# First full kernel for the macaron block: top-1 expert FFN, latent attention with rotary keys, and the FFN again, on five engines with hand-placed semaphores

A Trainium2 kernel in raw Bass, reviewed for correctness before it was run.

## The reference

~~~python
import numpy as np
import jax
import jax.numpy as jnp
def _softmax(x, axis=-1):
    return jax.nn.softmax(x, axis=axis)
def _gelu(x):
    return jax.nn.gelu(x, approximate=True)
def _silu(x):
    return jax.nn.silu(x)
def _sigmoid(x):
    return jax.nn.sigmoid(x)
def _layernorm(x, axis=-1, eps=1e-05):
    m = jnp.mean(x, axis=axis, keepdims=True)
    v = jnp.var(x, axis=axis, keepdims=True)
    return (x - m) / jnp.sqrt(v + eps)
def _scatter_add(tgt, idx, src, axis=0):
    return tgt.at[idx].add(src)
def _segment_sum(src, seg, n):
    return jax.ops.segment_sum(src, seg, n)
kernel_name = 'mk_macaron_d1_jaxref_r4_68d7b1'
def setup_inputs(seed: int=0):
    np.random.seed(seed)
    _w = jnp.asarray
    def _L0_attn_setup():
        import jax, jax.numpy as jnp
        import numpy as np
        import math
        D_MODEL, D_C, D_R, NH = (256, 128, 32, 16)
        HD = D_MODEL // NH
        B, T = (2, 512)
        def _rope_tables(T, d_R):
            inv_freq = 1.0 / 10000.0 ** (jnp.arange(0, d_R, 2, dtype=jnp.float32) / d_R)
            t = jnp.arange(T, dtype=jnp.float32)
            freqs = jnp.outer(t, inv_freq)
            return (jnp.cos(freqs), jnp.sin(freqs))
        def _rotary_apply(x, cos, sin):
            d = x.shape[-1]
            x1, x2 = (x[..., :d // 2], x[..., d // 2:])
            return jnp.concatenate([x1 * cos - x2 * sin, x2 * cos + x1 * sin], axis=-1)
        key = jax.random.key(seed)
        ks = jax.random.split(key, 8)
        s = lambda fan_in: 1.0 / math.sqrt(fan_in)
        return {'x': jax.random.normal(ks[0], (B, T, D_MODEL), jnp.float32), 'W_kv_down': jax.random.normal(ks[1], (D_MODEL, D_C), jnp.float32) * s(D_MODEL), 'W_k_up': jax.random.normal(ks[2], (D_C, D_MODEL), jnp.float32) * s(D_C), 'W_v_up': jax.random.normal(ks[3], (D_C, D_MODEL), jnp.float32) * s(D_C), 'W_q': jax.random.normal(ks[4], (D_MODEL, D_MODEL), jnp.float32) * s(D_MODEL), 'W_q_rope': jax.random.normal(ks[5], (D_MODEL, D_R), jnp.float32) * s(D_MODEL), 'W_k_rope': jax.random.normal(ks[6], (D_C, D_R), jnp.float32) * s(D_C), 'W_o': jax.random.normal(ks[7], (D_MODEL, D_MODEL), jnp.float32) * s(D_MODEL)}
    _L0_attn_in = _L0_attn_setup()
    def _L0_ffn_setup():
        import jax, jax.numpy as jnp
        import numpy as np
        B, S, D, E = (4, 1024, 256, 8)
        key = jax.random.key(seed)
        k1, k2, k3, k4, k5 = jax.random.split(key, 5)
        scale = 1.0 / np.sqrt(D)
        return {'x': jax.random.normal(k1, (B, S, D), dtype=jnp.float32), 'Wg': jax.random.normal(k2, (D, D), dtype=jnp.float32) * scale, 'bg': jnp.zeros((D,), dtype=jnp.float32), 'We': jax.random.normal(k3, (E, D, D), dtype=jnp.float32) * scale, 'be': jnp.zeros((E, D), dtype=jnp.float32)}
    _L0_ffn_in = _L0_ffn_setup()
    _d = {'L0_attn_x': _L0_attn_in['x'], 'L0_attn_W_kv_down': _L0_attn_in['W_kv_down'], 'L0_attn_W_k_up': _L0_attn_in['W_k_up'], 'L0_attn_W_v_up': _L0_attn_in['W_v_up'], 'L0_attn_W_q': _L0_attn_in['W_q'], 'L0_attn_W_q_rope': _L0_attn_in['W_q_rope'], 'L0_attn_W_k_rope': _L0_attn_in['W_k_rope'], 'L0_attn_W_o': _L0_attn_in['W_o'], 'L0_ffn_Wg': _L0_ffn_in['Wg'], 'L0_ffn_bg': _L0_ffn_in['bg'], 'L0_ffn_We': _L0_ffn_in['We'], 'L0_ffn_be': _L0_ffn_in['be']}
    _x0 = _d['L0_attn_x']
    _d['L0_attn_x'] = jax.random.normal(jax.random.fold_in(jax.random.key(seed), 1), (16, 512, 256), dtype=_x0.dtype)
    del _x0
    return _d
def reference(L0_attn_x, L0_attn_W_kv_down, L0_attn_W_k_up, L0_attn_W_v_up, L0_attn_W_q, L0_attn_W_q_rope, L0_attn_W_k_rope, L0_attn_W_o, L0_ffn_Wg, L0_ffn_bg, L0_ffn_We, L0_ffn_be):
    def _L0_attn_ref(x, W_kv_down, W_k_up, W_v_up, W_q, W_q_rope, W_k_rope, W_o):
        import jax, jax.numpy as jnp
        import numpy as np
        import math
        D_MODEL, D_C, D_R, NH = (256, 128, 32, 16)
        HD = D_MODEL // NH
        B, T = (2, 512)
        def _rope_tables(T, d_R):
            inv_freq = 1.0 / 10000.0 ** (jnp.arange(0, d_R, 2, dtype=jnp.float32) / d_R)
            t = jnp.arange(T, dtype=jnp.float32)
            freqs = jnp.outer(t, inv_freq)
            return (jnp.cos(freqs), jnp.sin(freqs))
        def _rotary_apply(x, cos, sin):
            d = x.shape[-1]
            x1, x2 = (x[..., :d // 2], x[..., d // 2:])
            return jnp.concatenate([x1 * cos - x2 * sin, x2 * cos + x1 * sin], axis=-1)
        Bb, Tt, _ = x.shape
        cos, sin = _rope_tables(Tt, D_R)
        cos = cos[None]
        sin = sin[None]
        c_kv = x @ W_kv_down
        k_rope = _rotary_apply(c_kv @ W_k_rope, cos, sin)
        k = (c_kv @ W_k_up).reshape(Bb, Tt, NH, HD)
        v = (c_kv @ W_v_up).reshape(Bb, Tt, NH, HD)
        q = (x @ W_q).reshape(Bb, Tt, NH, HD)
        q_rope = _rotary_apply(x @ W_q_rope, cos, sin)
        scale = math.sqrt(HD + D_R)
        scores = jnp.einsum('bqhd,bkhd->bhqk', q, k)
        scores = scores + jnp.einsum('bqr,bkr->bqk', q_rope, k_rope)[:, None]
        scores = scores / scale
        causal = jnp.triu(jnp.ones((Tt, Tt), dtype=bool), k=1)
        scores = jnp.where(causal[None, None], -jnp.inf, scores)
        w = jax.nn.softmax(scores, axis=-1)
        attn = jnp.einsum('bhqk,bkhd->bqhd', w, v).reshape(Bb, Tt, D_MODEL)
        return attn @ W_o
    def _L0_ffn_ref(x, Wg, bg, We, be):
        import jax, jax.numpy as jnp
        import numpy as np
        B, S, D, E = (4, 1024, 256, 8)
        probs = jax.nn.softmax(x @ Wg + bg, axis=-1)
        idx = jnp.argmax(probs, axis=-1)
        p = jnp.take_along_axis(probs, idx[..., None], axis=-1)[..., 0]
        e_idx = idx % We.shape[0]
        h = jax.nn.relu(jnp.einsum('bsd,edf->besf', x, We) + be[None, :, None, :])
        onehot = jax.nn.one_hot(e_idx, We.shape[0], dtype=x.dtype)
        out = jnp.einsum('besf,bse->bsf', h, onehot) * p[..., None]
        return out
    x = L0_attn_x
    x = x + 0.5 * _L0_ffn_ref(_layernorm(x, axis=-1), L0_ffn_Wg, L0_ffn_bg, L0_ffn_We, L0_ffn_be)
    x = x + _L0_attn_ref(_layernorm(x, axis=-1), L0_attn_W_kv_down, L0_attn_W_k_up, L0_attn_W_v_up, L0_attn_W_q, L0_attn_W_q_rope, L0_attn_W_k_rope, L0_attn_W_o)
    x = x + 0.5 * _L0_ffn_ref(_layernorm(x, axis=-1), L0_ffn_Wg, L0_ffn_bg, L0_ffn_We, L0_ffn_be)
    return x
_drawn_inputs = setup_inputs
def setup_inputs(seed=0):
    import zlib
    import numpy as np
    out = dict(_drawn_inputs(seed))
    spreads = {'L0_ffn_bg': (0.0, 0.8), 'L0_ffn_be': (0.0, 0.8)}
    factors = {}
    for name, (base, spread) in spreads.items():
        noise = np.random.default_rng([zlib.crc32(name.encode()), seed]).standard_normal(out[name].shape)
        drawn = base * np.exp(spread * noise) if base else spread * noise
        out[name] = jnp.asarray(drawn.astype(out[name].dtype))
    for name, factor in factors.items():
        out[name] = (out[name] * factor).astype(out[name].dtype)
    return out
~~~

## The kernel

A first version; none has passed the check yet.

The kernel runs the block as three phases that pass `x1` and `x2` through DRAM. Each FFN phase normalises a 128-token tile, finds the top gate logit, evaluates all eight experts and sums them with a one-hot weight. The attention phase pipelines 16 batches: a float16 pass finds row maxima, which enter the float32 score matmul as an extra contraction row. Columns of ones in `v` give the softmax sums, and projections for batch b+1 are slotted between the heads of batch b.

~~~python
from contextlib import ExitStack
import concourse.bass as bass
from concourse import mybir
from concourse.alu_op_type import AluOpType as ALU
F32 = mybir.dt.float32
F16 = mybir.dt.float16
BF16 = mybir.dt.bfloat16
U32 = mybir.dt.uint32
ACT = mybir.ActivationFunctionType
AX_X = mybir.AxisListType.X
P = 128
D = 256
DC = D // P
C = 128
R = 32
NH = 16
HD = D // NH
T = 512
TT = T // P
E = 8
EPS = 1e-5
MASKED = -1e30
GH = 4
NG = NH // GH
KC = 96
ROW_MAX = R + HD
SCALE = float(HD + R) ** -0.5
def ffn_phase(nc, name, psum, const, x_in, x_out, Wg, bg, We, be):
    tiles = x_in.shape[0] // P
    xv = x_in.rearrange("(t p) d -> t p d", p=P)
    ov = x_out.rearrange("(t p) d -> t p d", p=P)
    EB = 2
    NB = E // EB
    ctx = ExitStack()
    with ctx:
        def sb(n, shape, dt=F32):
            return ctx.enter_context(nc.sbuf_tensor(f"{name}_{n}", shape, dt))
        def sem(n):
            return ctx.enter_context(nc.semaphore(f"{name}_{n}"))
        wg = sb("wg", [P, DC, D])
        we = sb("we", [P, DC, E * D])
        bgb = sb("bgb", [P, D])
        beb = sb("beb", [P, E * D])
        x = sb("x", [P, 2, D])
        stats = sb("stats", [P, 6])
        mv = sb("mv", [P, 2])
        veps = sb("veps", [P, 1])
        power = sb("power", [P, 1])
        rstd = sb("rstd", [P, 1])
        xn = sb("xn", [P, D])
        xT = sb("xT", [P, DC, P])
        logits = sb("logits", [P, D])
        top = sb("top", [P, 8])
        top_at = sb("top_at", [P, 8], U32)
        expert_i = sb("expert_i", [P, 1], U32)
        expert = sb("expert", [P, 1])
        ids = sb("ids", [P, E])
        ntop = sb("ntop", [P, 1])
        junk = sb("junk", [P, D])
        esum = sb("esum", [P, 1])
        prob = sb("prob", [P, 1])
        weight = sb("weight", [P, E])
        pre = sb("pre", [P, 2, EB * D])
        acc = sb("acc", [P, 2, D])
        y = sb("y", [P, 2, D])
        xT_ps, gate_ps = psum[0], psum[1]
        ex_ps = psum[2:2 + NB]
        w_loaded = sem("w_loaded")
        x_loaded = [sem("x_loaded0"), sem("x_loaded1")]
        ids_ready = sem("ids_ready")
        ln_stats = sem("ln_stats")
        ln_aggr = sem("ln_aggr")
        var_eps = sem("var_eps")
        ln_rstd = sem("ln_rstd")
        xn_ready = sem("xn_ready")
        xT_ps_ready = sem("xT_ps_ready")
        xT_ready = sem("xT_ready")
        gate_ready = sem("gate_ready")
        experts_ready = sem("experts_ready")
        logits_ready = sem("logits_ready")
        dve_step = sem("dve_step")
        top_ready = sem("top_ready")
        esum_ready = sem("esum_ready")
        weight_ready = sem("weight_ready")
        pre_ready = sem("pre_ready")
        acc_step = sem("acc_step")
        y_ready = sem("y_ready")
        y_stored = [sem("y_stored0"), sem("y_stored1")]
        DVE_STEPS = 8
        with nc.Block() as block:
            @block.sync
            def _(sp):
                sp.dma_start(wg[:], Wg.rearrange("(c p) f -> p c f", p=P)).then_inc(w_loaded, 16)
                sp.dma_start(bgb[:], bg.partition_broadcast(P)).then_inc(w_loaded, 16)
                for c in range(DC):
                    sp.dma_start(we[:, c, :].rearrange("p (e f) -> p e f", e=E),
                                 We[:, c * P:(c + 1) * P, :].rearrange("e p f -> p e f")).then_inc(w_loaded, 16)
                sp.dma_start(beb[:], be.rearrange("e f -> (e f)").partition_broadcast(P)).then_inc(w_loaded, 16)
                for k in range(2):
                    sp.dma_start(x[:, k, :], xv[k]).then_inc(x_loaded[k], 16)
                with sp.Fori(0, tiles // 2) as i:
                    for k in range(2):
                        sp.wait_ge(y_ready, 2 * i + k + 1)
                        sp.nop(nofuse=True)
                        sp.dma_start(ov[2 * i + k], y[:, k, :]).then_inc(y_stored[k], 16)
                        if True:
                            sp.dma_start(x[:, k, :], xv[(2 * i + k + 2) % tiles]).then_inc(x_loaded[k], 16)
                for k in range(2):
                    sp.wait_ge(y_stored[k], 16 * (tiles // 2))
                    sp.nop(nofuse=True)
                    sp.wait_ge(x_loaded[k], 16 * (tiles // 2 + 1))
                    sp.nop(nofuse=True)
            @block.gpsimd
            def _(pool):
                nc.gpsimd.iota(ids[:], [[1, E]], base=0, channel_multiplier=0,
                               allow_small_or_imprecise_dtypes=True).then_inc(ids_ready, 1)
                nc.gpsimd.memset(power[:], -0.5).then_inc(var_eps, 1)
                with pool.Fori(0, tiles) as i:
                    pool.wait_ge(ln_aggr, i + 1)
                    pool.nop(nofuse=True)
                    nc.gpsimd.tensor_scalar(veps[:], mv[:, 1:2], EPS, None, ALU.add).then_inc(var_eps, 1)
                    pool.wait_ge(var_eps, i + 2)
                    nc.gpsimd.tensor_tensor(rstd[:], veps[:], power[:], ALU.pow).then_inc(ln_rstd, 1)
            @block.scalar
            def _(act):
                with act.Fori(0, tiles // 2) as i:
                    for k in range(2):
                        n = 2 * i + k
                        act.wait_ge(xT_ps_ready, n + 1)
                        nc.scalar.activation(xT[:], xT_ps[:, 0:DC * P].rearrange("p (c t) -> p c t", c=DC),
                                             ACT.Copy).then_inc(xT_ready, 1)
                        act.wait_ge(top_ready, n + 1)
                        nc.scalar.activation(junk[:], logits[:], ACT.Exp, bias=ntop[:, 0:1],
                                             accum_out=esum[:]).then_inc(esum_ready, 1)
            @block.vector
            def _(dve):
                dve.wait_ge(w_loaded, 16 * 5)
                dve.wait_ge(ids_ready, 1)
                with dve.Fori(0, tiles // 2) as i:
                    for k in range(2):
                        n = 2 * i + k
                        dve.wait_ge(x_loaded[k], 16 * (i + 1))
                        nc.vector.bn_stats(stats[:], x[:, k, :]).then_inc(ln_stats, 1)
                        dve.wait_ge(ln_stats, n + 1)
                        dve.nop(nofuse=True)
                        nc.vector.bn_aggr(mv[:], stats[:]).then_inc(ln_aggr, 1)
                        dve.wait_ge(ln_rstd, n + 1)
                        nc.vector.tensor_scalar(xn[:], x[:, k, :], mv[:, 0:1], rstd[:, 0:1],
                                                ALU.subtract, ALU.mult).then_inc(xn_ready, 1)
                        dve.wait_ge(gate_ready, n + 1)
                        nc.vector.tensor_tensor(logits[:], gate_ps[:, 0:D], bgb[:], ALU.add).then_inc(logits_ready, 1)
                        step = DVE_STEPS * n
                        dve.wait_ge(logits_ready, n + 1)
                        dve.nop(nofuse=True)
                        nc.vector.max(top[:], logits[:]).then_inc(dve_step, 1)
                        dve.wait_ge(dve_step, step + 1)
                        nc.vector.tensor_scalar(ntop[:], top[:, 0:1], -1.0, None, ALU.mult).then_inc(top_ready, 1)
                        nc.vector.max_index(top_at[:], top[:], logits[:]).then_inc(dve_step, 1)
                        dve.wait_ge(dve_step, step + 2)
                        nc.vector.tensor_scalar(expert_i[:], top_at[:, 0:1], E - 1, None, ALU.bitwise_and).then_inc(dve_step, 1)
                        dve.wait_ge(dve_step, step + 3)
                        nc.vector.tensor_copy(expert[:], expert_i[:]).then_inc(dve_step, 1)
                        dve.wait_ge(esum_ready, n + 1)
                        nc.vector.reciprocal(prob[:], esum[:]).then_inc(dve_step, 1)
                        dve.wait_ge(dve_step, step + 5)
                        nc.vector.tensor_scalar(prob[:], prob[:], 0.5, None, ALU.mult).then_inc(dve_step, 1)
                        dve.wait_ge(dve_step, step + 6)
                        nc.vector.tensor_scalar(weight[:], ids[:], expert[:, 0:1], prob[:, 0:1],
                                                ALU.is_equal, ALU.mult).then_inc(dve_step, 1)
                        dve.wait_ge(dve_step, step + 7)
                        nc.vector.tensor_copy(acc[:, 0, :], x[:, k, :]).then_inc(dve_step, 1)
                        dve.wait_ge(dve_step, step + 8)
                        a = 0
                        for b in range(NB):
                            dve.wait_ge(experts_ready, NB * n + b + 1)
                            nc.vector.tensor_tensor(pre[:, 0, :], ex_ps[b][:], beb[:, b * EB * D:(b + 1) * EB * D],
                                                    ALU.add).then_inc(pre_ready, 1)
                            dve.wait_ge(pre_ready, 2 * (NB * n + b) + 1)
                            nc.vector.tensor_scalar(pre[:, 1, :], pre[:, 0, :], 0.0, None, ALU.max).then_inc(pre_ready, 1)
                            dve.wait_ge(pre_ready, 2 * (NB * n + b) + 2)
                            for h in range(EB):
                                e = EB * b + h
                                last = e == E - 1
                                if last and True:
                                    dve.wait_ge(y_stored[k], 16 * i)
                                ins = nc.vector.scalar_tensor_tensor(
                                    y[:, k, :] if last else acc[:, 1 - a, :], pre[:, 1, h * D:(h + 1) * D],
                                    weight[:, e:e + 1], acc[:, a, :], ALU.mult, ALU.add)
                                if last:
                                    ins.then_inc(y_ready, 1)
                                else:
                                    ins.then_inc(acc_step, 1)
                                    dve.wait_ge(acc_step, (E - 1) * n + e + 1)
                                a = 1 - a
            @block.tensor
            def _(pe):
                pe.wait_ge(w_loaded, 16 * 5)
                with pe.Fori(0, tiles) as n:
                    pe.wait_ge(xn_ready, n + 1)
                    for c in range(DC):
                        last = nc.tensor.transpose(xT_ps[:, c * P:(c + 1) * P], xn[:, c * P:(c + 1) * P], const["ident"][:])
                    last.then_inc(xT_ps_ready, 1)
                    pe.wait_ge(xT_ready, n + 1)
                    pe.wait_ge(logits_ready, n)
                    for c in range(DC):
                        last = nc.tensor.matmul(gate_ps[:, 0:D], xT[:, c, :], wg[:, c, :], start=c == 0, stop=c == DC - 1)
                    last.then_inc(gate_ready, 1)
                    for b in range(NB):
                        pe.wait_ge(y_ready, n)
                        for c in range(DC):
                            last = nc.tensor.matmul(ex_ps[b][:], xT[:, c, :], we[:, c, b * EB * D:(b + 1) * EB * D],
                                                    start=c == 0, stop=c == DC - 1)
                        last.then_inc(experts_ready, 1)
def attention_phase(nc, psum, const, x_in, x_out, W, rope_table, scratch):
    NB = x_in.shape[0] // T
    xv = x_in.rearrange("(b t p) d -> b p t d", p=P, t=TT)
    ov = x_out.rearrange("(b t p) d -> b p t d", p=P, t=TT)
    ctx = ExitStack()
    with ctx:
        def sb(n, shape, dt=F32):
            return ctx.enter_context(nc.sbuf_tensor(f"at_{n}", shape, dt))
        def sem(n):
            return ctx.enter_context(nc.semaphore(f"at_{n}"))
        w_down = sb("w_down", [P, DC, C])
        w_q = sb("w_q", [P, DC, D])
        w_qr = sb("w_qr", [P, DC, 2 * R])
        w_ku = sb("w_ku", [P, D])
        w_kr = sb("w_kr", [P, 2 * R])
        w_vu = sb("w_vu", [P, D])
        w_o = sb("w_o", [P, NG, D])
        rope = sb("rope", [2 * R, T])
        maskq = sb("maskq", [P, P], BF16)
        maskk = sb("maskk", [P, P], BF16)
        x = sb("x", [P, TT, D])
        stats = sb("stats", [P, TT, 6])
        mv = sb("mv", [P, TT, 2])
        veps = sb("veps", [P, TT])
        power = sb("power", [P, TT])
        rstd = sb("rstd", [P, TT])
        xn = sb("xn", [P, TT, D])
        xT = sb("xT", [P, DC, T])
        ckvT = sb("ckvT", [P, T])
        qc = sb("qc", [P, DC, T])
        kc = sb("kc", [P, DC, T])
        qc16 = sb("qc16", [P, DC, T], F16)
        kc16 = sb("kc16", [P, DC, T], F16)
        turned = sb("turned", [R, 2, T])
        rot = sb("rot", [R, 2, T])
        rot16 = sb("rot16", [R, 2, T], F16)
        v = sb("v", [P, TT, NH, 2 * HD])
        qs = sb("qs", [KC, NH, T])
        ks = sb("ks", [KC, NH, T])
        qs16 = sb("qs16", [KC, NH, T], F16)
        ks16 = sb("ks16", [KC, NH, T], F16)
        nmax = sb("nmax", [P, GH, TT])
        nmaxT = sb("nmaxT", [GH * TT, P])
        K_OFF = [0, T, T + 3 * P + P, T + 3 * P]
        K_N = [T - P * j for j in range(TT)]
        probs = sb("probs", [P, 2, GH, sum(K_N)])
        sums = sb("sums", [P, T])
        o_n = sb("o_n", [P, NG, T])
        res = sb("res", [P, TT, D])
        SC = psum[0:3]
        MX = psum[3:5]
        O = psum[5]
        PJ = psum[6:8]
        w_loaded = sem("w_loaded")
        zeroed = sem("zeroed")
        masks_made = sem("masks_made")
        stacks_set = sem("stacks_set")
        x_loaded = sem("x_loaded")
        res_loaded = sem("res_loaded")
        ln_stats = sem("ln_stats")
        ln_aggr = sem("ln_aggr")
        var_eps = sem("var_eps")
        ln_rstd = sem("ln_rstd")
        xn_ready = sem("xn_ready")
        pj_ready = [sem("pj_ready0"), sem("pj_ready1")]
        pj_free = [sem("pj_free0"), sem("pj_free1")]
        rot_step = sem("rot_step")
        rot_ready = sem("rot_ready")
        half_ready = sem("half_ready")
        scratch_written = sem("scratch_written")
        stack_loaded = [sem(f"stack_loaded{g}") for g in range(NG)]
        mx_ready = sem("mx_ready")
        mx_free = sem("mx_free")
        nmax_written = sem("nmax_written")
        nmax_loaded = [sem(f"nmax_loaded{g}") for g in range(NG)]
        sc_ready = sem("sc_ready")
        probs_ready = sem("probs_ready")
        o_ready = sem("o_ready")
        o_free = sem("o_free")
        norm_step = sem("norm_step")
        y_stored = sem("y_stored")
        N_SC = 3 * NH
        N_MX = 12 * NG
        N_O = NG + 2
        N_PJ = (6, 5)
        def pj(b, u):
            return u % 2, N_PJ[u % 2] * b + u // 2
        def wait_out(eng, b, u):
            bank, before = pj(b, u)
            eng.wait_ge(pj_free[bank], before + 1)
        with nc.Block() as block:
            @block.sync
            def _(sp):
                w = 0
                for dst, src in ((w_down[:], W["kv_down"].rearrange("(c p) n -> p c n", p=P)),
                                 (w_q[:], W["q"].rearrange("(c p) n -> p c n", p=P)),
                                 (w_qr[:, :, 0:R], W["q_rope"].rearrange("(c p) n -> p c n", p=P)),
                                 (w_qr[:, :, R:R + R // 2], W["q_rope"].rearrange("(c p) n -> p c n", p=P)[:, :, R // 2:R]),
                                 (w_qr[:, :, R + R // 2:2 * R], W["q_rope"].rearrange("(c p) n -> p c n", p=P)[:, :, 0:R // 2]),
                                 (w_ku[:], W["k_up"]), (w_vu[:], W["v_up"]),
                                 (w_kr[:, 0:R], W["k_rope"]),
                                 (w_kr[:, R:R + R // 2], W["k_rope"][:, R // 2:R]),
                                 (w_kr[:, R + R // 2:2 * R], W["k_rope"][:, 0:R // 2]),
                                 (rope[:], rope_table)):
                    sp.dma_start(dst, src).then_inc(w_loaded, 16)
                    w += 16
                sp.wait_ge(zeroed, 1)
                sp.nop(nofuse=True)
                sp.wait_ge(stacks_set, 1)
                sp.nop(nofuse=True)
                for h in range(NH):
                    hq, g = h % GH, h // GH
                    sp.dma_start(w_o[32 * hq:32 * hq + HD, g, :], W["o"][h * HD:(h + 1) * HD, :]).then_inc(w_loaded, 16)
                def load_x(b):
                    sp.dma_start(x[:], xv[b]).then_inc(x_loaded, 16)
                def write_scratch(b):
                    for u in (3, 4, 6, 7):
                        wait_out(sp, b, u)
                        sp.nop(nofuse=True)
                    sp.dma_start(scratch["q"][b].rearrange("(c p) n -> p c n", p=P), qc[:]).then_inc(scratch_written, 16)
                    sp.dma_start(scratch["k"][b].rearrange("(c p) n -> p c n", p=P), kc[:]).then_inc(scratch_written, 16)
                    sp.wait_ge(half_ready, 4 * b + 4)
                    sp.nop(nofuse=True)
                    sp.dma_start(scratch["q16"][b].rearrange("(c p) n -> p c n", p=P), qc16[:]).then_inc(scratch_written, 16)
                    sp.dma_start(scratch["k16"][b].rearrange("(c p) n -> p c n", p=P), kc16[:]).then_inc(scratch_written, 16)
                def load_stack(b, g, first):
                    if g == 0:
                        sp.wait_ge(scratch_written, 64 * (b + 1))
                        sp.nop(nofuse=True)
                        sp.wait_ge(half_ready, 4 * b + 4)
                        sp.nop(nofuse=True)
                    if not first:
                        sp.wait_ge(sc_ready, N_SC * (b - 1) + 3 * GH * (g + 1))
                        sp.nop(nofuse=True)
                    slots = slice(g * GH, (g + 1) * GH)
                    for k, (dst, key, r) in enumerate(((qs, "q", rot[:, 0, :]), (ks, "k", rot[:, 1, :]),
                                                       (qs16, "q16", rot16[:, 0, :]), (ks16, "k16", rot16[:, 1, :]))):
                        sp.dma_start(dst[0:R, slots, :], r.unsqueeze(1).broadcast_to([R, GH, T])).then_inc(stack_loaded[g], 16)
                        src = scratch[key][b][g * GH * HD:(g + 1) * GH * HD, :].rearrange("(h r) n -> r h n", r=HD)
                        sp.dma_start(dst[R:R + HD, slots, :], src).then_inc(stack_loaded[g], 16)
                def load_max(b, g):
                    sp.wait_ge(mx_free, N_MX * b + 12 * (g + 1))
                    sp.nop(nofuse=True)
                    row = scratch["nmax"][b, g]
                    sp.dma_start(row.rearrange("(s q) -> s q", q=P), nmaxT[:]).then_inc(nmax_written, 16)
                    sp.wait_ge(nmax_written, 16 * (NG * b + g + 1))
                    sp.nop(nofuse=True)
                    sp.dma_start(qs[ROW_MAX:ROW_MAX + 1, g * GH:(g + 1) * GH, :],
                                 row.rearrange("(o h t) -> o h t", o=1, t=T)).then_inc(nmax_loaded[g], 16)
                def store(b):
                    sp.wait_ge(o_free, N_O * (b + 1))
                    sp.nop(nofuse=True)
                    sp.dma_start(ov[b], res[:]).then_inc(y_stored, 16)
                def body(b, first, last):
                    load_stack(b, 3, first)
                    if not last:
                        sp.wait_ge(xn_ready, b + 2)
                        sp.nop(nofuse=True)
                    if not first:
                        store(b - 1)
                        sp.wait_ge(y_stored, 16 * b)
                        sp.nop(nofuse=True)
                    sp.dma_start(res[:], xv[b]).then_inc(res_loaded, 16)
                    load_max(b, 2)
                    if not last:
                        write_scratch(b + 1)
                        sp.dma_start(x[:], xv[(b + 2) % NB]).then_inc(x_loaded, 16)
                        load_stack(b + 1, 0, False)
                    load_max(b, 3)
                    if not last:
                        load_stack(b + 1, 1, False)
                        load_max(b + 1, 0)
                        load_stack(b + 1, 2, False)
                        load_max(b + 1, 1)
                load_x(0)
                write_scratch(0)
                sp.wait_ge(xn_ready, 1)
                sp.nop(nofuse=True)
                load_x(1)
                for g in range(3):
                    load_stack(0, g, True)
                load_max(0, 0)
                load_max(0, 1)
                body(0, True, False)
                with sp.Fori(1, NB - 1) as b:
                    body(b, False, False)
                body(NB - 1, False, True)
                store(NB - 1)
                sp.wait_ge(y_stored, 16 * NB)
                sp.nop(nofuse=True)
                sp.wait_ge(x_loaded, 16 * (NB + 1))
                sp.nop(nofuse=True)
            @block.gpsimd
            def _(pool):
                nc.gpsimd.memset(power[:], -0.5).then_inc(var_eps, 1)
                nc.gpsimd.memset(w_o[:], 0.0)
                nc.gpsimd.memset(qs16[:], 0.0)
                nc.gpsimd.memset(ks16[:], 0.0)
                nc.gpsimd.memset(v[:], 1.0)
                nc.gpsimd.memset(maskq[:], 0.0)
                nc.gpsimd.memset(maskk[:], 0.0).then_inc(zeroed, 1)
                pool.wait_ge(zeroed, 1)
                nc.gpsimd.affine_select(out=maskq[:], in_=maskq[:], compare_op=ALU.is_ge, fill=MASKED,
                                        base=0, pattern=[[-1, P]], channel_multiplier=1)
                nc.gpsimd.affine_select(out=maskk[:], in_=maskk[:], compare_op=ALU.is_ge, fill=MASKED,
                                        base=0, pattern=[[1, P]], channel_multiplier=-1).then_inc(masks_made, 1)
                def ln(b):
                    pool.wait_ge(ln_aggr, b + 1)
                    pool.nop(nofuse=True)
                    nc.gpsimd.tensor_scalar(veps[:], mv[:, :, 1], EPS, None, ALU.add).then_inc(var_eps, 1)
                    pool.wait_ge(var_eps, b + 2)
                    nc.gpsimd.tensor_tensor(rstd[:], veps[:], power[:], ALU.pow).then_inc(ln_rstd, 1)
                def halves(b, first):
                    if not first:
                        pool.wait_ge(scratch_written, 64 * b)
                        pool.wait_ge(stack_loaded[NG - 1], 128 * b)
                    pool.wait_ge(rot_ready, 2 * b + 1)
                    pool.nop(nofuse=True)
                    nc.gpsimd.tensor_copy(rot16[:, 0, :], rot[:, 0, :]).then_inc(half_ready, 1)
                    for u in (3, 4, 6, 7):
                        wait_out(pool, b, u)
                        pool.nop(nofuse=True)
                    nc.gpsimd.tensor_copy(qc16[:], qc[:]).then_inc(half_ready, 1)
                    nc.gpsimd.tensor_copy(kc16[:], kc[:]).then_inc(half_ready, 1)
                    pool.wait_ge(rot_ready, 2 * b + 2)
                    pool.nop(nofuse=True)
                    nc.gpsimd.tensor_copy(rot16[:, 1, :], rot[:, 1, :]).then_inc(half_ready, 1)
                ln(0)
                halves(0, True)
                with pool.Fori(1, NB) as b:
                    ln(b)
                    halves(b, False)
            @block.vector
            def _(dve):
                nc.vector.memset(qs[:], 0.0)
                nc.vector.memset(ks[:], 1.0).then_inc(stacks_set, 1)
                dve.wait_ge(w_loaded, 16 * (11 + NH))
                def ln(b, first):
                    dve.wait_ge(x_loaded, 16 * (b + 1))
                    for t in range(TT):
                        last = nc.vector.bn_stats(stats[:, t, :], x[:, t, :])
                    last.then_inc(ln_stats, 1)
                    dve.wait_ge(ln_stats, b + 1)
                    dve.nop(nofuse=True)
                    for t in range(TT):
                        last = nc.vector.bn_aggr(mv[:, t, :], stats[:, t, :])
                    last.then_inc(ln_aggr, 1)
                    dve.wait_ge(ln_rstd, b + 1)
                    if not first:
                        dve.wait_ge(pj_ready[1], pj(b - 1, 1)[1] + 1)
                    for t in range(TT):
                        last = nc.vector.tensor_scalar(xn[:, t, :], x[:, t, :], mv[:, t, 0:1], rstd[:, t:t + 1],
                                                       ALU.subtract, ALU.mult)
                    last.then_inc(xn_ready, 1)
                def rotate(b, s, u, first):
                    bank, before = pj(b, u)
                    dve.wait_ge(pj_ready[bank], before + 1)
                    if not first:
                        dve.wait_ge(stack_loaded[NG - 1], 128 * b)
                    if not (first and s == 0):
                        dve.wait_ge(rot_ready, 2 * b + s)
                    nc.vector.tensor_tensor(turned[:, 0, :], PJ[bank][0:R, :], rope[0:R, :], ALU.mult)
                    nc.vector.tensor_tensor(turned[:, 1, :], PJ[bank][R:2 * R, :], rope[R:2 * R, :],
                                            ALU.mult).then_inc(pj_free[bank], 1)
                    dve.wait_ge(pj_free[bank], before + 1)
                    nc.vector.tensor_tensor(rot[:, s, :], turned[:, 0, :], turned[:, 1, :], ALU.add).then_inc(rot_ready, 1)
                def maxima(b, g, quarter, first):
                    for j in range(3 * quarter, 3 * quarter + 3):
                        use = N_MX * b + 12 * g + j
                        bank = MX[j % 2]
                        dve.wait_ge(mx_ready, use + 1)
                        if j == 0:
                            ins = nc.vector.tensor_reduce(nmax[:, :, 0], bank[:].rearrange("p (h k) -> p h k", h=GH),
                                                          AX_X, ALU.max, negate=True)
                        elif j < 3:
                            h = 2 * (j - 1)
                            ins = nc.vector.tensor_reduce(nmax[:, h:h + 2, 1], bank[:].rearrange("p (h k) -> p h k", h=2),
                                                          AX_X, ALU.max, negate=True)
                        elif j < 7:
                            ins = nc.vector.tensor_reduce(nmax[:, j - 3, 2:3], bank[:, 0:3 * P], AX_X, ALU.max, negate=True)
                        elif j < 11:
                            ins = nc.vector.tensor_reduce(nmax[:, j - 7, 3:4], bank[:], AX_X, ALU.max, negate=True)
                        else:
                            if not (first and g == 0):
                                dve.wait_ge(nmax_written, 16 * (NG * b + g))
                            ins = nc.vector.tensor_copy(nmaxT[:], bank[0:GH * TT, 0:P])
                        ins.then_inc(mx_free, 1)
                def normalise(b, g):
                    dve.wait_ge(o_ready, N_O * b + g + 1)
                    dve.nop(nofuse=True)
                    nc.vector.stream_shuffle(sums[:], O[:], [HD] * HD + list(range(HD, 32))).then_inc(norm_step, 1)
                    dve.wait_ge(norm_step, 2 * (NG * b + g) + 1)
                    nc.vector.reciprocal(sums[:], sums[:]).then_inc(norm_step, 1)
                    dve.wait_ge(norm_step, 2 * (NG * b + g) + 2)
                    nc.vector.tensor_tensor(o_n[:, g, :], O[:], sums[:], ALU.mult).then_inc(o_free, 1)
                def output(b):
                    dve.wait_ge(res_loaded, 16 * (b + 1))
                    for half in range(2):
                        dve.wait_ge(o_ready, N_O * b + NG + half + 1)
                        nc.vector.tensor_tensor(res[:, 2 * half:2 * half + 2, :],
                                                O[:].rearrange("p (t d) -> p t d", t=2),
                                                res[:, 2 * half:2 * half + 2, :], ALU.add).then_inc(o_free, 1)
                def body(b, first, last):
                    for s in range(NH):
                        g, hq = s // GH, s % GH
                        if hq == 0 and not (first and g == 0):
                            normalise(b, g - 1) if g else normalise(b - 1, NG - 1)
                        if s == 0 and not last:
                            ln(b + 1, False)
                        if s == 2 and not first:
                            output(b - 1)
                        if s == 4 and not last:
                            rotate(b + 1, 0, 5, False)
                        if s == 5 and not last:
                            rotate(b + 1, 1, 8, False)
                        if g < 2:
                            maxima(b, g + 2, hq, False)
                        elif not last:
                            maxima(b + 1, g - 2, hq, False)
                ln(0, True)
                rotate(0, 0, 5, True)
                rotate(0, 1, 8, True)
                for g in range(2):
                    for quarter in range(4):
                        maxima(0, g, quarter, True)
                body(0, True, False)
                with dve.Fori(1, NB - 1) as b:
                    body(b, False, False)
                body(NB - 1, False, True)
                normalise(NB - 1, NG - 1)
                output(NB - 1)
            @block.scalar
            def _(act):
                def copy_out(b, u, first):
                    bank, before = pj(b, u)
                    act.wait_ge(pj_ready[bank], before + 1)
                    src = PJ[bank]
                    if u < 2:
                        if u == 0 and not first:
                            act.wait_ge(pj_ready[1], pj(b - 1, 5)[1] + 1)
                        dst = xT[:, u, :]
                    elif u == 2:
                        if not first:
                            act.wait_ge(pj_ready[0], pj(b - 1, 10)[1] + 1)
                        dst = ckvT[:]
                    elif u in (3, 4):
                        if u == 3 and not first:
                            act.wait_ge(scratch_written, 64 * b)
                        dst = qc[:, u - 3, :]
                    elif u in (6, 7):
                        dst = kc[:, u - 6, :]
                    else:
                        if u == 9 and not first:
                            act.wait_ge(o_ready, N_O * (b - 1) + NG)
                        t = 2 * (u - 9)
                        dst = v[:, t:t + 2, :, 0:HD]
                        src = src.rearrange("p (t h d) -> p t h d", t=2, h=NH)
                    nc.scalar.activation(dst, src if u >= 9 else src[:], ACT.Copy).then_inc(pj_free[bank], 1)
                def exps(b, g, hq, first):
                    if hq == 0 and not (first and g < 2):
                        before = N_O * b + g - 2 if g >= 2 else N_O * (b - 1) + g + 2
                        act.wait_ge(o_ready, before + 1)
                    h = GH * g + hq
                    for j in range(3):
                        act.wait_ge(sc_ready, N_SC * b + 3 * h + j + 1)
                        n = K_N[2] if j == 2 else T
                        at = j * T
                        nc.scalar.activation(probs[:, g % 2, hq, at:at + n], SC[j][:, 0:n], ACT.Exp,
                                             scale=SCALE).then_inc(probs_ready, 1)
                def body(b, first, last):
                    for s in range(NH):
                        exps(b, s // GH, s % GH, first)
                        if s == 1:
                            copy_out(b, 9, first)
                            copy_out(b, 10, first)
                        if not last:
                            for u in {2: (0, 1), 3: (2, 3, 4), 5: (6, 7)}.get(s, ()):
                                copy_out(b + 1, u, False)
                for u in (0, 1, 2, 3, 4, 6, 7):
                    copy_out(0, u, True)
                body(0, True, False)
                with act.Fori(1, NB - 1) as b:
                    body(b, False, False)
                body(NB - 1, False, True)
            @block.tensor
            def _(pe):
                pe.wait_ge(w_loaded, 16 * (11 + NH))
                pe.wait_ge(masks_made, 1)
                ident, identb = const["ident"], const["identb"]
                def project(b, u, first):
                    bank, before = pj(b, u)
                    if not (first and u < 2):
                        pe.wait_ge(pj_free[bank], before)
                    out = PJ[bank]
                    if u < 2:
                        if u == 0:
                            pe.wait_ge(xn_ready, b + 1)
                        for t in range(TT):
                            last = nc.tensor.transpose(out[:, t * P:(t + 1) * P], xn[:, t, u * P:(u + 1) * P], ident[:])
                    elif u in (2, 3, 4, 5):
                        if u == 2:
                            wait_out(pe, b, 0)
                            wait_out(pe, b, 1)
                        for c in range(DC):
                            lhsT = {2: w_down[:, c, :], 3: w_q[:, c, 0:P], 4: w_q[:, c, P:2 * P], 5: w_qr[:, c, :]}[u]
                            last = nc.tensor.matmul(out[0:lhsT.shape[-1], :], lhsT, xT[:, c, :], start=c == 0, stop=c == DC - 1)
                    elif u in (6, 7, 8):
                        if u == 6:
                            wait_out(pe, b, 2)
                        lhsT = {6: w_ku[:, 0:P], 7: w_ku[:, P:2 * P], 8: w_kr[:]}[u]
                        last = nc.tensor.matmul(out[0:lhsT.shape[-1], :], lhsT, ckvT[:], start=True, stop=True)
                    else:
                        for k in range(2):
                            t = 2 * (u - 9) + k
                            last = nc.tensor.matmul(out[:, k * D:(k + 1) * D], ckvT[:, t * P:(t + 1) * P], w_vu[:],
                                                    start=True, stop=True)
                    last.then_inc(pj_ready[bank], 1)
                def maxima(b, g, quarter, first):
                    if quarter == 0:
                        pe.wait_ge(stack_loaded[g], 128 * (b + 1))
                    for j in range(3 * quarter, 3 * quarter + 3):
                        use = N_MX * b + 12 * g + j
                        out = MX[j % 2]
                        if not (first and g == 0 and j < 2):
                            pe.wait_ge(mx_free, use if j == 11 else use - 1)
                        if j == 11:
                            last = nc.tensor.transpose(out[0:GH * TT, 0:P], nmax[:].rearrange("p h i -> p (h i)"), ident[:])
                        else:
                            if j == 0:
                                i, heads = 0, range(GH)
                            elif j < 3:
                                i, heads = 1, range(2 * (j - 1), 2 * j)
                            elif j < 7:
                                i, heads = 2, (j - 3,)
                            else:
                                i, heads = 3, (j - 7,)
                            n = P * (i + 1)
                            for k, hq in enumerate(heads):
                                slot = GH * g + hq
                                nc.tensor.matmul(out[:, k * n:(k + 1) * n], qs16[:, slot, i * P:(i + 1) * P],
                                                 ks16[:, slot, 0:n], start=True, stop=False)
                                last = nc.tensor.matmul(out[:, (k + 1) * n - P:(k + 1) * n], identb[:], maskq[:],
                                                        start=False, stop=True)
                        last.then_inc(mx_ready, 1)
                def scores(b, g, hq, first):
                    slot = GH * g + hq
                    if hq == 0:
                        pe.wait_ge(stack_loaded[g], 128 * (b + 1))
                        pe.wait_ge(nmax_loaded[g], 16 * (b + 1))
                    for j in range(3):
                        if not (first and slot == 0):
                            pe.wait_ge(probs_ready, N_SC * b + 3 * slot + j - 2)
                        for kt in ((0,), (1, 3), (2,))[j]:
                            at = K_OFF[kt] - j * T
                            n = K_N[kt]
                            nc.tensor.matmul(SC[j][:, at:at + n], ks[:, slot, kt * P:(kt + 1) * P],
                                             qs[:, slot, kt * P:T], start=True, stop=False)
                            last = nc.tensor.matmul(SC[j][:, at:at + P], identb[:], maskk[:], start=False, stop=True)
                        last.then_inc(sc_ready, 1)
                def weigh(b, g, first):
                    if not (first and g == 0):
                        pe.wait_ge(o_free, N_O * b + g)
                    pe.wait_ge(probs_ready, N_SC * b + 3 * GH * (g + 1))
                    if g == 0:
                        wait_out(pe, b, 9)
                        wait_out(pe, b, 10)
                    for kt in range(TT):
                        for hq in range(GH):
                            last = nc.tensor.matmul(O[32 * hq:32 * hq + 32, kt * P:T], v[:, kt, GH * g + hq, :],
                                                    probs[:, g % 2, hq, K_OFF[kt]:K_OFF[kt] + K_N[kt]],
                                                    start=kt == 0, stop=kt == TT - 1)
                    last.then_inc(o_ready, 1)
                def output(b):
                    for half in range(2):
                        pe.wait_ge(o_free, N_O * b + NG + half)
                        for k in range(2):
                            t = 2 * half + k
                            for g in range(NG):
                                last = nc.tensor.matmul(O[:, k * D:(k + 1) * D], o_n[:, g, t * P:(t + 1) * P], w_o[:, g, :],
                                                        start=g == 0, stop=g == NG - 1)
                        last.then_inc(o_ready, 1)
                def body(b, first, last):
                    for s in range(NH):
                        g, hq = s // GH, s % GH
                        scores(b, g, hq, first)
                        if hq == 0 and not (first and g == 0):
                            weigh(b, g - 1, first) if g else weigh(b - 1, NG - 1, False)
                        if s == 1:
                            project(b, 9, False)
                            project(b, 10, False)
                        if s == 2 and not first:
                            output(b - 1)
                        if not last:
                            for u in {2: (0, 1), 3: (2, 3, 4), 4: (5, 6), 5: (7, 8)}.get(s, ()):
                                project(b + 1, u, False)
                        if g < 2:
                            maxima(b, g + 2, hq, False)
                        elif not last:
                            maxima(b + 1, g - 2, hq, False)
                for u in range(9):
                    project(0, u, True)
                for g in range(2):
                    for quarter in range(4):
                        maxima(0, g, quarter, True)
                body(0, True, False)
                with pe.Fori(1, NB - 1) as b:
                    body(b, False, False)
                body(NB - 1, False, True)
                weigh(NB - 1, NG - 1, False)
                output(NB - 1)
def build(nc, a, rope_table, out):
    N = a["x"].shape[0]
    x1 = nc.dram_tensor("x1", [N, D], F32, kind="Internal").ap()
    x2 = nc.dram_tensor("x2", [N, D], F32, kind="Internal").ap()
    scratch = {k: nc.dram_tensor(f"scratch_{k}", [N // T, D, T], F16 if "16" in k else F32, kind="Internal").ap()
               for k in ("q", "k", "q16", "k16")}
    scratch["nmax"] = nc.dram_tensor("scratch_nmax", [N // T, NG, GH * T], F32, kind="Internal").ap()
    with ExitStack() as ctx:
        psum = [ctx.enter_context(nc.psum_tensor(f"bank{i}", [P, 512], F32)) for i in range(8)]
        ident = ctx.enter_context(nc.sbuf_tensor("ident", [P, P], F32))
        identb = ctx.enter_context(nc.sbuf_tensor("identb", [P, P], BF16))
        made = ctx.enter_context(nc.semaphore("ident_made"))
        with nc.Block() as block:
            @block.gpsimd
            def _(pool):
                nc.gpsimd.memset(ident[:], 0.0)
                nc.gpsimd.memset(identb[:], 0.0).then_inc(made, 1)
                pool.wait_ge(made, 1)
                for m in (ident, identb):
                    nc.gpsimd.affine_select(out=m[:], in_=m[:], compare_op=ALU.not_equal, fill=1.0,
                                            base=0, pattern=[[-1, P]], channel_multiplier=1)
        const = {"ident": ident, "identb": identb}
        ffn = (a["Wg"], a["bg"], a["We"], a["be"])
        ffn_phase(nc, "f1", psum, const, a["x"], x1, *ffn)
        attention_phase(nc, psum, const, x1, x2, a, rope_table, scratch)
        ffn_phase(nc, "f2", psum, const, x2, out, *ffn)
def rope_constants(np):
    inv = (np.float32(1.0) / np.power(np.float32(10000.0), np.arange(0, R, 2, dtype=np.float32) / np.float32(R))).astype(np.float32)
    angle = np.outer(inv, np.arange(T, dtype=np.float32)).astype(np.float32)
    cos, sin = np.cos(angle), np.sin(angle)
    return np.concatenate([cos, cos, -sin, sin])
def kernel(**inputs):
    import numpy as np
    import concourse.bacc as bacc
    from concourse.bass_utils import run_bass_kernel_spmd
    nc = bacc.Bacc("TRN2", target_bir_lowering=False, num_devices=1)
    x = np.ascontiguousarray(inputs["L0_attn_x"])
    shape = x.shape
    arrays = {"x": x.reshape(-1, shape[-1])}
    for name in inputs:
        if name != "L0_attn_x":
            short = name.replace("L0_attn_W_", "").replace("L0_ffn_", "")
            arrays[short] = np.ascontiguousarray(inputs[name])
    arrays["rope_table"] = rope_constants(np)
    aps = {n: nc.dram_tensor(f"in_{n}", v.shape, mybir.dt.from_np(v.dtype), kind="ExternalInput").ap()
           for n, v in arrays.items()}
    out = nc.dram_tensor("out", arrays["x"].shape, F32, kind="ExternalOutput").ap()
    build(nc, aps, aps["rope_table"], out)
    r = run_bass_kernel_spmd(nc, [{f"in_{n}": v for n, v in arrays.items()}], core_ids=[0])
    return r.results[0]["out"].reshape(shape)
~~~

## The check

The check is the build for the chip, then a run in the instruction-level simulator with its race detector on. The run must end, and the outputs must be finite and agree with the reference within bounds. The ways it can end:

A. it passes
B. a data race: two accesses to the same memory (SBUF, PSUM or DRAM) that nothing orders, a PSUM bank conflict among them
C. a semaphore race: a wait that different increments can meet, or an increment or clear that is not ordered with a wait and can change what the wait sees
D. deadlock or hang: instructions wait on each other for ever, whether the build finds the cycle, the simulator stops, or the run times out
E. NaN or inf turns up in an output or on the way
F. wrong values: finite, but they differ from the reference by more than the check allows
G. a read of memory that was never written or still holds another tile's data, or an access out of bounds
H. the build refuses the kernel: no space, an operand or instruction that the hardware rules do not allow, or a check of the builder such as low-precision accumulation
I. the chip stops the program with an error

## The review, before the run

**SBUF space.** The attention tensors add up to 211,952 bytes per partition. The largest are `probs` 40,960, `qs` and `ks` 32,768 each, and `qs16` and `ks16` 16,384 each. With `ident` and `identb` the total is 212,720. The Trainium skill's SBUF page leaves about 208 KiB, or 212,992 bytes. The margin is 272 bytes before alignment and built-in constants. This place deserves the least trust, though the sum fits.

**Stacks and `rot`.** `load_stack(b+1, g)` overwrites `qs`, `ks`, `qs16` and `ks16` after `sc_ready >= 48*b + 12*(g+1)`. `maxima(b, g)` precedes `scores(b, g)` in PE order, so both readers are finished.
- `rotate` waits only on `stack_loaded[NG - 1]`, although four groups of DMAs read `rot`.
- Groups 0 to 2 are covered indirectly: PE waits on their semaphores in `maxima`, and the vector engine then waits on `mx_ready`.
- Pool inherits that order through `rot_ready` before it rewrites `rot16`.

**Projection banks.** Bank 0 serves u = 0, 2, 4, 6, 8, 10 and bank 1 serves 1, 3, 5, 7, 9, matching `N_PJ = (6, 5)`. ScalarE and VectorE both increment `pj_free`. PE waits for `before` frees ahead of each reuse, so the increments are serial and no wait is ambiguous. The reuse waits for `xT` (u=5), `ckvT` (u=10), `xn` (u=1) and `v` (fourth `weigh`) each name the last reader.

**Scores and probabilities.** PE waits for `probs_ready` at 3*slot + j − 2, which is the previous head's use of `SC[j]`. `probs` has two halves, and `exps` waits for the `weigh` two groups back: o_ready 6b+g−1, or 6(b−1)+g+3 across batches.

**Bank O.** Each batch makes four `weigh` and two output uses, so `N_O = 6`. All `o_ready` and `o_free` targets match that order. Four accumulation groups are open at once, each in its own 32-partition quadrant. The Trainium skill's PSUM page clears written bits per bank and quadrant, so they do not disturb each other. In `scores`, the mask matmul closes a group before the next `start=True`.

**Maxima.** There are 12 uses per group, alternating `MX` banks with target `use - 1`. The transpose at j = 11 waits for `use`, so `nmax` is complete. `nmaxT` is protected by `nmax_written`.

**Deadlock.** In body b the sync engine needs:
- `xn_ready` from step 0;
- `o_free` from step 2;
- group-2 maxima from step 3;
- projections and halves from step 5;
- group-3 maxima from step 7;
- next-batch maxima from steps 11 and 15.

PE never needs a load that comes later in that list than its own step. `nmax_loaded[2]` is issued after step 3 and needed at step 8. `nmax_loaded[3]` is issued after step 7 and needed at step 12. The prologue and last body also close: `x_loaded` reaches 16*(NB+1) with 17 loads.

**FFN.** `DVE_STEPS = 8` equals the eight `dve_step` increments. `pre_ready` advances by 2 per bank and `acc_step` by 7 per tile. `x` is reloaded after `y_ready`, and `y` is rewritten after `y_stored[k] >= 16*i`. Each `x_loaded[k]` ends at 33 loads, as the tail waits. `ex_ps` waits on `y_ready`.

**Initialisation and layout.** Rows 49 to 95 are zero in `qs` and one in `ks`, so they add nothing. PE sees the memsets through `zeroed` and `stacks_set`, then the `w_o` loads, then `w_loaded`. `K_OFF = [0, 512, 1024, 896]` agrees with the `SC` columns. The swapped rotary columns match the table `[cos, cos, -sin, sin]`. The `turned` product reads partitions 32 to 63 for both inputs, so there is no quadrant mismatch.

**Numerics.** The float16 maximum cancels, because numerator and sum share it. The −1e30 mask exponentiates to zero and every row sum is near one or above. A flipped argmax would need a tie near 1e-6.

**Residual doubts.** These are the narrow SBUF margin, builder rules for column-tiled float32 matmuls and `stream_shuffle` from PSUM, and one indirect ordering chain.

Chances: A 0.63, B 0.10, C 0.03, D 0.04, E 0.02, F 0.06, G 0.02, H 0.09, I 0.01.

Forecast: A

## The result

The version passed the check.

## Why

The evidence is one passing run with the race detector on. No line was removed or altered in another run, so each slip below is reasoning, not run.

**Vector-engine overwrite of `rot`.** Four groups of DMAs read it, yet of their semaphores `rotate` names only `dve.wait_ge(stack_loaded[NG - 1], 128 * b)`. Take the call for batch b+1 at s == 4 of body b.
- Group 3 is covered by that wait.
- Groups 0 and 1 of batch b had their maxima in steps 8 to 15 of body b-1, or in the prologue for batch 0. Group 2 has its maxima in steps 0 to 3 of body b.
- PE opens each with `pe.wait_ge(stack_loaded[g], 128 * (b + 1))`, and the vector engine has passed each `mx_ready` before s == 4.

The `pj_ready` wait in `rotate` gives the same order for groups 0 to 2, since PE projects u = 5 of batch b+1 in step 4, after those waits. Were the projection and the rotation both ahead of step 0, neither the `mx_ready` waits nor the `pj_ready` wait would order it after the group 2 copies.

**Stack overwrite.** `sp.wait_ge(sc_ready, N_SC * (b - 1) + 3 * GH * (g + 1))` counts three scores per head, so it passes only after the last head of the group. PE issues that group's maxima earlier, so the float16 stacks are free too. A target short by one head would not by itself cover the last head's rows.

**Bank reuse by count.** `scores` waits for `probs_ready` at N_SC*b + 3*slot + j - 2. The previous head's exponential out of `SC[j]` is number N_SC*b + 3*(slot-1) + j + 1, the same value. One less would let PE write `SC[j]` while ScalarE reads it.

**Shared bank O.** Four heads accumulate together, each at `O[32 * hq:32 * hq + 32, kt * P:T]`, in its own quadrant. A first matmul clears written bits per bank and quadrant, as the review says, so the four open groups leave each other's bits alone. Each head's 32 output rows fill its quadrant, so a second head placed there would have overwritten the first one's sums.

**Padding rows.** The all-ones upper half of `v` gives the sums in rows 16 to 31 of each quadrant. After `normalise` those rows of `o_n` are about 1, and `nc.gpsimd.memset(w_o[:], 0.0)` cancels them. Without it, the `output` matmuls would read memory that this phase never wrote.

**Progress.** PE needs `nmax_loaded[2]` at step 8. The sync engine issues that load once group 2 maxima end in step 3, before `write_scratch(b + 1)`. Had `load_max(b, 2)` stood after `load_max(b, 3)`, the kernel would hang before step 8. `load_max(b, 3)` waits for the last of the group 3 maxima, the copy into `nmaxT`. The vector engine makes that copy only after `dve.wait_ge(nmax_written, 16 * (NG * b + g))`, and the last increment it counts comes from `load_max(b, 2)`.

**Phase ends.** The FFN prefetch wraps with `% tiles`, so each slot is loaded 33 times, and `sp.wait_ge(x_loaded[k], 16 * (tiles // 2 + 1))` drains the surplus before SBUF is released. `sp.wait_ge(y_stored[k], 16 * (tiles // 2))` completes `x1` before attention reads it.

**Space.** The tensors total 212,720 bytes per partition against about 208 KiB.

The run does not show how close the outputs came to the bounds, which argmax gaps occurred, or how much space the builder really had left.

## On a chip

The Trainium skill's ScalarE page measures `Exp` up to 165 ULP off in [1,2). No chip run is shown, and speed is untested too.

## The review in hindsight

The forecast was right. What decided it was the semaphore arithmetic done with values: the `probs_ready` target matched to the previous head's use of `SC[j]`, the `o_ready` targets from `N_O = 6`, and the list of steps the sync engine needs set against the steps at which PE needs each load. The indirect protection of `rot` was traced through `mx_ready` instead of being dismissed or called a race.

One gap: the hand-over between phases was barely treated. The review says the `x_loaded[k]` count matches the tail. It does not say why this matters: the surplus prefetch would otherwise land in SBUF that the next phase reuses. Nor does it check that `x1` and `x2` are complete in DRAM before the next phase loads them. The tail waits in the sync block close both points. It also passes over the FFN routing, where `ALU.bitwise_and` with `E - 1` stands for `idx % 8`.

## What to carry to other kernels

When one buffer has several readers and the overwriting engine waits on only one of them, follow each other reader through the engines in between until a wait reaches the writer, and note which position in the loop that depends on. For a pipelined loop driven by one DMA queue, list the step each queued wait needs beside the step at which each load is first used, and add the waits of other engines on that queue's own DMAs, such as `nmax_written`; progress needs every load to be issued before its use. Where a prefetch wraps round, count the surplus loads and check that the tail drains them before the memory is released.
